# A change to a kernel

A Trainium2 kernel in raw Bass. Each change is traced through the code before it is run; then its result is given, and at the end why.

## The kernel

This version passes the check below. Parts that the changes do not touch are left out, as marked.

~~~python
from contextlib import ExitStack
import concourse.bass as bass
from concourse import mybir
# ... lines 4 to 9 stand in the diff
ACT = mybir.ActivationFunctionType
AX = mybir.AxisListType
P = 128
EPS = 1e-5
class Phase:
    def __init__(self, nc, name):
        self.nc, self.name, self.stack, self.used = nc, name, ExitStack(), []
    def __enter__(self):
        return self
    def __exit__(self, *exc):
        done = self.stack.__exit__(*exc)
        if self.used and exc[0] is None:
            self.nc.clear_and_free_semaphores(self.used)
            self.nc.all_engine_barrier()
        return done
    def sb(self, name, shape, dt=F32):
        return self.stack.enter_context(self.nc.sbuf_tensor(f"{self.name}_{name}", shape, dt))
    def ps(self, name, shape, dt=F32):
        return self.stack.enter_context(self.nc.psum_tensor(f"{self.name}_{name}", shape, dt))
    def sem(self, name):
        self.used.append(self.nc.alloc_semaphore(f"{self.name}_{name}"))
        return self.used[-1]
    def sems(self, name, n):
        return [self.sem(f"{name}{i}") for i in range(n)]
    def block(self):
        return self.stack.enter_context(self.nc.Block())
class Chain:
    def __init__(self, eng, sem, per_tile=0):
        self.eng, self.sem, self.per_tile, self.base, self.n = eng, sem, per_tile, 0, 0
    def at(self, t):
        self.base, self.n = t * self.per_tile, 0
    def __call__(self, ins):
        self.go(ins)
        self.wait(self.n)
    def go(self, ins):
        self.n += 1
        ins.then_inc(self.sem, 1)
    def wait(self, n):
        self.eng.wait_ge(self.sem, self.base + n)
    def end(self):
        assert self.n == self.per_tile, (self.n, self.per_tile)
def tiles(eng, n, stages, ring=2):
    most = max(lag for lag, _ in stages)
    start = -(-(most + ring) // ring) * ring
    stop = start + max(0, (n - 1 - start) // ring) * ring
    def step(s, r):
        for lag, f in stages:
            if not isinstance(s, int) or 0 <= s - lag < n:
                f(s - lag, (r - lag) % ring)
    for s in range(start):
        step(s, s)
    if stop > start:
        with eng.Fori(start // ring, stop // ring) as i:
            for r in range(ring):
                step(i * ring + r, r)
    for s in range(max(start, stop), n + most):
        step(s, s)
def at_least(eng, sem, t, back, scale=1):
    if not isinstance(t, int) or t - back >= 0:
        eng.wait_ge(sem, (t - back + 1) * scale)
def landed(eng, sems, t, j, ring, back=0):
    if not isinstance(t, int) or t - back * ring >= 0:
        eng.wait_ge(sems[j], (t - j + (1 - back) * ring) * (16 // ring))
def landed_n(eng, sems, t, j, ring, n, back=0):
    if not isinstance(t, int) or t - back * ring >= 0:
        eng.wait_ge(sems[j], (t - j + (1 - back) * ring) * (16 * n // ring))
def pair_landed(eng, sems, t, j, n, back=0):
    if not isinstance(t, int) or t >= back:
        k = (j - back) % 2
        eng.wait_ge(sems[k], (t - back - k + 2) * (8 * n))
def layer_norm(v, chain, x, st, mv, rows, waited):
    chain(v.bn_stats(st[0:rows, :], x))
    v.sem_inc(waited, 1)
    chain(v.bn_aggr(mv[0:rows, 0:2], st[0:rows, :]))
    chain(v.tensor_scalar(mv[0:rows, 2:3], mv[0:rows, 1:2], EPS, None, ALU.add))
class Shared:
    pass
def constants(nc, g, top):
    g.ident = top.sb("ident", [P, P])
    g.ones = top.sb("ones", [P, P])
    g.onesb = top.sb("onesb", [P, P], BF16)
    g.before = top.sb("before", [P, P])
    g.upto = top.sb("upto", [P, P], BF16)
    g.after = top.sb("after", [P, P])
    g.count = top.sb("count", [P, P])
    g.pidx = top.sb("pidx", [P, 1])
    g.minus_half = top.sb("minus_half", [P, 64])
    with Phase(nc, "const") as ph:
        wide = ph.sb("wide", [P, P], I32)
        narrow = ph.sb("narrow", [P, 1], I32)
# ... lines 100 to 102 left out
        def _(pool):
            step = Chain(pool, filled)
# ... lines 105 to 107 left out
            step(pool.affine_select(out=g.ident[:, :], in_=g.ident[:, :], compare_op=ALU.not_equal, fill=1.0,
                                    base=0, pattern=[[-1, P]], channel_multiplier=1))
            step(pool.affine_select(out=g.before[:, :], in_=g.before[:, :], compare_op=ALU.is_gt, fill=0.0,
                                    base=0, pattern=[[1, P]], channel_multiplier=-1))
            step(pool.affine_select(out=g.upto[:, :], in_=g.upto[:, :], compare_op=ALU.is_ge, fill=0.0,
                                    base=0, pattern=[[1, P]], channel_multiplier=-1))
            step(pool.affine_select(out=g.after[:, :], in_=g.after[:, :], compare_op=ALU.is_gt, fill=0.0,
                                    base=0, pattern=[[-1, P]], channel_multiplier=1))
            step(pool.iota(wide[:, :], pattern=[[1, P]], base=0, channel_multiplier=0))
            step(pool.iota(narrow[:, :], pattern=[[0, 1]], base=0, channel_multiplier=1))
            step(pool.tensor_copy(g.count[:, :], wide[:, :]))
            step(pool.tensor_copy(g.pidx[:, :], narrow[:, :]))
def index_tables(nc, g, place, recD, recS, edge0, src, dst, attr):
    ET, EP, NH, PAD, ZERO, N = g.ET, g.EP, g.NH, g.PAD, g.ZERO, g.N
# ... lines 122 to 124 left out
    with Phase(nc, "index") as ph:
        keys = ph.sb("keys", [P, 2, ET], I32)
        hi = ph.sb("hi", [P, 2, ET], I32)
        lo = ph.sb("lo", [P, 2, ET], I32)
        keyf = ph.sb("keyf", [P, 2, ET])
        att = ph.sb("att", [P, ET, 8])
        row = ph.sb("row", [P, 2, EP], I32)
        hirow = ph.sb("hirow", [NH, EP], I32)
# ... lines 133 to 143 left out
        same = ph.sb("same", [P, 2, P])
# ... lines 145 to 203 left out
        def _(v):
# ... lines 205 to 207 left out
            step = Chain(v, setup)
            step(v.memset(seen[:, 0, :, :], 0.0))
            v.wait_ge(keyed, 32)
            step(v.tensor_single_scalar(hi[:, :, :], keys[:, :, :], 7, ALU.logical_shift_right))
            step(v.tensor_single_scalar(lo[:, :, :], keys[:, :, :], P - 1, ALU.bitwise_and))
            step(v.tensor_copy(keyf[:, :, :], keys[:, :, :]))
            for n in range(2):
                step(v.tensor_tensor(is_hi[:, n, :, :], hi[:, n, :].unsqueeze(2).to_broadcast([P, ET, NH]),
                                     g.count[:, 0:NH].unsqueeze(1).to_broadcast([P, ET, NH]), ALU.is_equal))
                step(v.tensor_tensor(is_lo[:, n, :, :], lo[:, n, :].unsqueeze(2).to_broadcast([P, ET, P]),
                                     g.count[:, :].unsqueeze(1).to_broadcast([P, ET, P]), ALU.is_equal))
            v.wait_ge(loaded, 48)
            for n in range(2):
                step(v.tensor_single_scalar(hirow[:, :], row[0:NH, n, :], 7, ALU.logical_shift_right))
# ... lines 222 to 236 left out
            step(v.tensor_tensor(incl[:, :, :], incl[:, :, :], total, ALU.subtract))
            for n in range(2):
                first, degree = tab[:, 2 + 2 * n, :], tab[:, 1 + 2 * n, :]
                step(v.tensor_scalar(first, incl[:, n, :], hi_first[:, n:n + 1], None, ALU.add))
                step(v.tensor_copy(degree, total[:, n, :]))
                step(v.tensor_scalar(nodes[:, n, :], first, -ZERO, None, ALU.add))
                step(v.scalar_tensor_tensor(nodes[:, n, :], degree, 0.0, nodes[:, n, :], ALU.is_gt, ALU.mult))
# ... lines 244 to 248 left out
            chain = Chain(v, look_step, 5)
            def take(t, j):
                at_least(v, looked, t, 0)
                chain.at(t)
                at_least(v, look_step, t, 1, 5)
                chain.go(v.tensor_tensor(prod[:, 0:3, :], psL[:, j, 0:3 * P].rearrange("p (c l) -> p c l", l=P),
                                         is_lo[:, 0, t, :].unsqueeze(1).to_broadcast([P, 3, P]), ALU.mult))
                chain.go(v.tensor_tensor(prod[:, 3:5, :], psL[:, 2 + j, 0:2 * P].rearrange("p (c l) -> p c l", l=P),
                                         is_lo[:, 1, t, :].unsqueeze(1).to_broadcast([P, 2, P]), ALU.mult))
                for n in range(2):
                    chain.go(v.scalar_tensor_tensor(same[:, n, :],
                                                    row[:, n, :].rearrange("p (q t) -> p t q", t=ET)[:, t, :],
                                                    keyf[:, n, bass.ds(t, 1)], g.after[:, :], ALU.is_equal, ALU.mult,
                                                    accum_out=earlier[:, t, n:n + 1]))
                chain.wait(2)
                chain.go(v.tensor_reduce(look[:, t, :], prod[:, :, :], AX.X, ALU.add))
                chain.end()
# ... lines 266 to 275 left out
            step(v.tensor_scalar(keyf[:, 1, :], keyf[:, 1, :], float(N - 1), None, ALU.min))
            step(v.tensor_copy(recS[:, :, 0:1], keyf[:, 0, :].unsqueeze(2)))
            step(v.tensor_scalar(keyf[:, 0, :], keyf[:, 0, :], float(N - 1), None, ALU.min))
            step(v.tensor_copy(recD[:, :, 1:2].bitcast(I32), keyf[:, 0, :].unsqueeze(2)))
            step(v.tensor_copy(recD[:, :, 3:4].bitcast(I32), look[:, :, 0:1]))
            step(v.tensor_copy(recS[:, :, 1:2].bitcast(I32), keyf[:, 0, :].unsqueeze(2)))
            step(v.tensor_copy(recS[:, :, 2:3].bitcast(I32), keyf[:, 1, :].unsqueeze(2)))
# ... lines 283 to 287 left out
def gcn_tables(nc, g, top, gammas, betas, Ws, bs):
# ... lines 289 to 291 left out
    G = 4
# ... lines 293 to 303 left out
    with Phase(nc, "gcnt") as ph:
# ... lines 305 to 312 left out
        loaded, transposed, copied, stored, rows, step_done, one, linked, unlinked, weighed, summed, high, low, placed = (
# ... lines 314 to 317 left out
        def _(sp):
# ... lines 319 to 335 left out
            for at in (0, 32):
                sp.dma_start(g.wsum[at:at + 1, :].bitcast(F32), link[:, :].bitcast(F32)).then_inc(placed, 16)
            sp.wait_ge(unlinked, 1)
            for at in (4, 5):
                sp.dma_start(g.wsum[at:at + 1, :].bitcast(F32), unlink[:, :].bitcast(F32)).then_inc(placed, 16)
            sp.wait_ge(low, ET // G)
            for at, part in ((1, 0), (2, 0), (3, 1)):
                sp.dma_start(g.wsum[at:at + 1, :].bitcast(F32), parts[:, part, :].bitcast(F32)).then_inc(placed, 16)
# ... lines 344 to 366 left out
        def _(v):
            step = Chain(v, step_done)
# ... lines 369 to 372 left out
            step(v.scalar_tensor_tensor(g.head[:, :], g.edgeD[:, :, 0], float(g.N), g.head[:, :], ALU.is_lt, ALU.mult))
# ... lines 374 to 379 left out
            for k in range(ET // G):
                v.wait_ge(high, k + 1)
                v.tensor_tensor(parts[:, 1, k * 512:(k + 1) * 512], psW[0:1, k % 2, :],
                                parts[:, 0, k * 512:(k + 1) * 512].bitcast(F32), ALU.subtract).then_inc(low, 1)
def node_rows(g, t):
    return g.N - (g.NT - 1) * P if isinstance(t, int) and t == g.NT - 1 else P
def records_and_stats(nc, g, place, recD, recS, edge0, x, total, square):
    D, NT, ET, R = g.D, g.NT, g.ET, 8
    assert NT in (2 * ET - 1, 2 * ET)
    with Phase(nc, "stats") as ph:
# ... lines 390 to 395 left out
        at = ph.sb("at", [P, R // 2, 2], I32)
# ... lines 397 to 416 left out
        def _(v):
            v.memset(total[:, :], 0.0).then_inc(cleared, 1)
            v.memset(square[:, :], 0.0).then_inc(cleared, 1)
            chain = Chain(v, stat_step, 3)
            def stats(t, j):
# ... lines 422 to 424 left out
                chain.at(t)
                layer_norm(v, chain, xt[0:r, j, :], st[:, j, :], mv[:, j, :], r, waited)
                chain.end()
            def norm(t, j):
# ... lines 429 to 431 left out
                v.tensor_scalar(xn[0:r, j, :], xt[0:r, j, :], mv[0:r, j, 0:1], rstd[0:r, j:j + 1],
                                ALU.subtract, ALU.mult).then_inc(normed, 1)
# ... lines 434 to 447 left out
        def _(pe):
            def add_up(t, j):
                r = node_rows(g, t)
                first, last = isinstance(t, int) and t == 0, isinstance(t, int) and t == NT - 1
                at_least(pe, normed, t, 0)
                pe.matmul(psN[0:1, :], g.ones[0:r, 0:1], xn[0:r, j, :], start=first, stop=last)
                at_least(pe, squared, t, 0)
                mm = pe.matmul(psQ[0:1, :], g.ones[0:r, 0:1], xsq[0:r, j, :], start=first, stop=last)
# ... lines 456 to 458 left out
        def _(pool):
            def scatter(t, j):
                landed_n(pool, stored, t, j, R // 2, 2, 1)
                pool.tensor_copy(at[:, j, :], place[:, :, bass.ds(t, 1)].rearrange("p n o -> p (n o)"))
# ... lines 463 to 466 left out
                for n, (table, rec) in enumerate(((g.recS, rec12), (g.recD, rec4))):
                    pool.indirect_dma_start(table, bass.IndirectOffsetOnAxis(ap=at[:, j, n:n + 1], axis=0),
# ... lines 469 to 482 left out
def gcn_layer(nc, g, layer, source, place, first, total, square, last, rows):
    D, ET, N, R = g.D, g.ET, g.N, 4
    C = D // P
    KW = g.wsum.shape[0]
    L = 2 if first else 0
    with Phase(nc, f"gcn{layer}") as ph:
# ... lines 489 to 501 left out
        idx = ph.sb("idx", [P, R, 1], I32)
        xt = ph.sb("xt", [P, R, D])
        xn = ph.sb("xn", [P, R, D]) if first else xt
# ... lines 505 to 543 left out
        def _(pool):
            def gather(s, j):
                at_least(pool, aggregated if not first else normed, s, R)
                landed(pool, landed_x, s, j, R, 1)
                pool.tensor_copy(idx[:, j, :], g.edgeD[:, tile(s), place:place + 1].bitcast(I32)).then_inc(staged, 1)
# ... lines 549 to 567 left out
            tiles(pool, ET, ([(3, root)] if first else []) + [(0, ahead)], R)
        @block.tensor
        def _(pe):
# ... lines 571 to 580 left out
            def aggregate(s, j):
                if first:
# ... lines 583 to 610 left out
        def _(act):
# ... lines 612 to 639 left out
            tiles(act, ET, [(L + 4, carry)] + ([(1, norm)] if first else []) + [(L + 1, heighten), (L + 1, stage_w)]
                  + ([] if last else [(L + 5, sq_diff)]), R)
        @block.vector
        def _(v):
            step = Chain(v, prep)
# ... lines 645 to 649 left out
            def parts_of(row, at):
                step(v.tensor_copy(vb0[:, at, :], row))
                step(v.tensor_tensor(vb0[:, at + 1, :], row, vb0[:, at, :].bitcast(F32), ALU.subtract))
# ... lines 653 to 656 left out
            def moment_chain():
# ... lines 658 to 660 left out
                step(v.scalar_tensor_tensor(var[:, :], mom[:, 1, :], EPS, sq[:, :], ALU.add, ALU.subtract))
# ... lines 662 to 665 left out
                step(v.tensor_tensor(c[:, :], gb[:, 1, :], sq[:, :], ALU.subtract))
# ... lines 667 to 671 left out
            def lower_weights():
                for h in range(C):
                    v.wait_ge(w_high, h + 1)
                    v.scalar_tensor_tensor(wa_lo[:, h, :], wt[:, h, :], a[:, h:h + 1], wa_hi[:, h, :].bitcast(F32),
                                           ALU.mult, ALU.subtract).then_inc(w_low, 1)
# ... lines 677 to 682 left out
            chain = Chain(v, stat_step, 3)
            def stats(s, j):
                landed(v, landed_x, s, j, R)
                at_least(v, rooted, s, R, 2)
                chain.at(s)
                layer_norm(v, chain, xt[:, j, :], st[:, j, :], mv[:, j, :], P, waited)
                chain.end()
            def lower(s, j):
                at_least(v, high, s, 0)
                at_least(v, projected, s, R)
                v.tensor_tensor(agg_lo[:, j, :, :].rearrange("p c l -> p (c l)"), psA[:, j, :],
                                agg_hi[:, j, :, :].rearrange("p c l -> p (c l)").bitcast(F32), ALU.subtract).then_inc(low, 1)
# ... lines 695 to 698 left out
            def lower_carry(s, j):
                at_least(v, carry_high, s, 0)
                v.tensor_tensor(vb[32:33, :], psZ[0:1, j % 2, :], vb[0:1, :].bitcast(F32), ALU.subtract)\
                    .then_inc(carried, 1)
            def differ(s, j):
# ... lines 704 to 707 left out
                else:
                    at_least(v, squared, s, R)
                    v.scalar_tensor_tensor(diff[:, j, :], psZ[:, j % 2, :], 0.0, bias, ALU.max, ALU.subtract)\
# ... lines 711 to 716 left out
            tiles(v, ET, ([] if last else [(L + 6, add)]) + [(L + 4, lower_carry), (L + 4, differ), (L + 1, lower)]
                  + ([(0, stats)] if first else []), R)
def route(nc, g, x, W_router, b_router, probs):
    D, NT, N, R = g.D, g.NT, g.N, 4
    C = D // P
    X = W_router.shape[1]
    TT = probs.shape[1]
    with Phase(nc, "route") as ph:
        wr = ph.sb("wr", [P, C, X])
        br = ph.sb("br", [P, X])
        idx = ph.sb("idx", [P, R, 1], I32)
# ... lines 728 to 762 left out
        def _(pool):
# ... lines 764 to 766 left out
                pool.tensor_copy(idx[:, j, :], g.node_row[:, 1, bass.ds(t, 1)]).then_inc(staged, 1)
                at_least(pool, staged, t, 0)
                pool.sem_inc(waited, 1)
                pool.indirect_dma_start(gt[:, j, :], None, g.conv[2],
                                        bass.IndirectOffsetOnAxis(ap=idx[:, j, :], axis=0)).then_inc(gathered[j], 16)
            def root(t, j):
                at_least(pool, stat_step, t, 0, 3)
                at_least(pool, normed, t, R)
                pool.tensor_tensor(rstd[:, j:j + 1], mv[:, j, 2:3], g.minus_half[:, 0:1], ALU.pow).then_inc(rooted, 1)
            tiles(pool, NT, [(0, gather), (2, root)], R)
            pool.wait_ge(soft, 5)
            pool.affine_select(out=probs[:, NT - 1, :], in_=probs[:, NT - 1, :], compare_op=ALU.is_ge, fill=-1.0,
                               base=N - 1 - (NT - 1) * P, pattern=[[0, X]], channel_multiplier=-1).then_inc(filled, 1)
        @block.tensor
        def _(pe):
            pe.wait_ge(weights, 32)
            def turn(t, j):
                at_least(pe, normed, t, 0)
                at_least(pe, copied, t, 2)
                for c in range(C):
                    mm = pe.transpose(psT[:, j % 2, c * P:(c + 1) * P], xn[:, j, c * P:(c + 1) * P], g.ident[:, :])
                mm.then_inc(turned, 1)
            def logits(t, j):
                at_least(pe, copied, t, 0)
                at_least(pe, taken, t, 2)
                for c in range(C):
                    mm = pe.matmul(psR[:, j % 2, 0:X], xT[:, j, c * P:(c + 1) * P], wr[:, c, :],
                                   start=(c == 0), stop=(c == C - 1))
                mm.then_inc(routed, 1)
            tiles(pe, NT, [(0, turn), (1, logits)], R)
        @block.scalar
        def _(act):
            def copy(t, j):
                r = node_rows(g, t)
                at_least(act, normed, t, 0)
                act.dma_start(g.xn[bass.ds(t * P, r), :], xn[0:r, j, :]).then_inc(nstored[j], 16)
                at_least(act, turned, t, 0)
                at_least(act, routed, t, R)
                act.copy(xT[:, j, :], psT[:, j % 2, :]).then_inc(copied, 1)
            tiles(act, NT, [(0, copy)], R)
            for j in range(R):
                act.wait_ge(nstored[j], 16 * len(range(j, NT, R)))
            act.wait_ge(shifted, 1)
            act.activation(probs[:, 0:NT, :], probs[:, 0:NT, :], ACT.Exp).then_inc(raised, 1)
        @block.vector
        def _(v):
            chain = Chain(v, stat_step, 3)
            def mix(t, j):
                landed(v, loaded, t, j, R)
                landed(v, gathered, t, j, R)
                at_least(v, rooted, t, R)
                v.tensor_tensor(xt[:, j, :], xt[:, j, :], gt[:, j, :], ALU.add).then_inc(mixed, 1)
                at_least(v, mixed, t, 0)
                chain.at(t)
                layer_norm(v, chain, xt[:, j, :], st[:, j, :], mv[:, j, :], P, waited)
                chain.end()
            def norm(t, j):
                at_least(v, rooted, t, 0)
                at_least(v, turned, t, R)
                landed(v, nstored, t, j, R, 1)
                v.tensor_scalar(xn[:, j, :], xt[:, j, :], mv[:, j, 0:1], rstd[:, j:j + 1],
                                ALU.subtract, ALU.mult).then_inc(normed, 1)
            def take(t, j):
                at_least(v, routed, t, 0)
                if isinstance(t, int) and t == 0:
                    v.wait_ge(weights, 32)
                v.tensor_tensor(probs[:, t, :], psR[:, j % 2, 0:X], br[:, :], ALU.add).then_inc(taken, 1)
            tiles(v, NT, [(0, mix), (1, norm), (3, take)], R)
            step = Chain(v, soft)
            v.wait_ge(taken, NT)
            live = probs[:, 0:NT, :]
            step(v.tensor_reduce(most[:, 0:NT], live, AX.X, ALU.max))
            v.tensor_tensor(live, live, most[:, 0:NT].unsqueeze(2).to_broadcast([P, NT, X]), ALU.subtract)\
                .then_inc(shifted, 1)
            v.wait_ge(raised, 1)
            step(v.tensor_reduce(whole[:, 0:NT], live, AX.X, ALU.add))
            step(v.reciprocal(whole[:, 0:NT], whole[:, 0:NT]))
            step(v.tensor_tensor(live, live, whole[:, 0:NT].unsqueeze(2).to_broadcast([P, NT, X]), ALU.mult))
            step(v.memset(probs[:, NT:TT, :], -1.0))
def choose(nc, g, probs, K, upto_tile, in_tile):
# ... lines 847 to 853 stand in the diff
        turned = ph.sb("turned", [P, J, P])
        count = ph.sb("count", [P, 1])
# ... lines 856 to 865 stand in the diff
        above = ph.sb("above", [P, TT, X], BF16)
        equal = ph.sb("equal", [P, TT, X], BF16)
        rank = ph.sb("rank", [P, TT, X])
        starts = ph.sb("starts", [P, X, TT])
        marks = ph.sb("marks", [P, J, P])
        psB = ph.ps("psB", [P, 2, 512])
        psC = ph.ps("psC", [P, 512])
        psW = ph.ps("psW", [P, 5, 512])
        turned_pe, turned_sb, setup, tried, totalled, step_done, spread, ready = (
            ph.sem(n) for n in ("turned_pe", "turned_sb", "setup", "tried", "totalled", "step", "spread", "ready"))
        summed, summed_sb, prefixed, marked, marks_pe, marks_sb, stored, final = (
            ph.sem(n) for n in ("summed", "summed_sb", "prefixed", "marked", "marks_pe", "marks_sb", "stored",
                                "final"))
        block = ph.block()
        assert J % G == 0 and TT * X % 512 == 0
        W = TT * X // 512
        @block.tensor
        def _(pe):
            for k in range(J // G):
                if k >= 2:
                    pe.wait_ge(turned_sb, k - 1)
                for m in range(G):
                    mm = pe.transpose(psB[:, k % 2, m * P:(m + 1) * P],
                                      flat[:, (k * G + m) * P:(k * G + m + 1) * P], g.ident[:, :])
                mm.then_inc(turned_pe, 1)
            def total(b, j):
                at_least(pe, tried, b, 0)
                pe.matmul(psC[:, 0:1], same_expert[:, :, :].rearrange("p q e -> p (q e)"), count[:, :],
                          start=True, stop=True).then_inc(totalled, 1)
            tiles(pe, BITS + 1, [(0, total)])
            for k in range(2):
                pe.wait_ge(ready, 1)
                pe.transpose(psB[:, 0, k * P:(k + 1) * P], both[:, k:k + 1].to_broadcast([P, P]), g.ident[:, :])\
                    .then_inc(spread, 1)
            pe.wait_ge(marked, 1)
            for n, mask in enumerate((equal, above)):
                pe.wait_ge(marked, n + 1)
                m = mask[:, :, :].rearrange("p t e -> p (t e)")
                for k in range(W):
                    mm = pe.matmul(psW[:, k, :], g.onesb[:, :], m[:, k * 512:(k + 1) * 512], start=True, stop=True)
                mm.then_inc(summed, 1)
                if n == 0:
                    pe.wait_ge(summed_sb, 1)
                    for k in range(W):
                        mm = pe.matmul(psW[:, k, :], g.upto[:, :], m[:, k * 512:(k + 1) * 512], start=True, stop=True)
                    mm.then_inc(prefixed, 1)
            m = above[:, :, :].rearrange("p t e -> p (t e)")
            for k in range(J // G):
                if k >= 2:
                    pe.wait_ge(marks_sb, k - 1)
                for h in range(G):
                    at = (k * G + h) * P
                    mm = pe.matmul(psB[:, k % 2, h * P:(h + 1) * P], m[:, at:at + P], g.upto[:, :], start=True, stop=True)
                mm.then_inc(marks_pe, 1)
        @block.scalar
        def _(act):
            for k in range(J // G):
                act.wait_ge(turned_pe, k + 1)
                act.copy(turned[:, k * G:(k + 1) * G, :].rearrange("p j l -> p (j l)"), psB[:, k % 2, :])\
                    .then_inc(turned_sb, 1)
            for n in range(2):
                act.wait_ge(summed, n + 1)
                for k in range(W):
                    ins = act.copy(in_tile[:, :, k * (512 // X):(k + 1) * (512 // X)],
                                   psW[:, k, :].rearrange("p (t e) -> p e t", e=X))
                ins.then_inc(summed_sb, 1)
                if n == 0:
                    act.wait_ge(final, 1)
            for k in range(J // G):
                act.wait_ge(marks_pe, k + 1)
                act.copy(marks[:, k * G:(k + 1) * G, :].rearrange("p j l -> p (j l)"), psB[:, k % 2, :])\
                    .then_inc(marks_sb, 1)
        @block.sync
        def _(sp):
            table = g.marks.rearrange("(j p) k l -> p j k l", p=P)
            sp.wait_ge(turned_sb, J // G)
            sp.dma_start(table[:, :, 1, :], turned[:, :, :]).then_inc(stored, 16)
            sp.wait_ge(marks_sb, J // G)
            sp.dma_start(table[:, :, 0, :], marks[:, :, :]).then_inc(stored, 16)
            sp.wait_ge(stored, 32)
        @block.vector
        def _(v):
# ... lines 948 to 972 stand in the diff
            v.wait_ge(spread, 2)
            init(v.tensor_copy(bound[:, :], psB[:, 0, 0:X]))
            init(v.tensor_copy(left[:, :], psB[:, 0, P:P + X]))
            wide = [P, TT, X]
            init(v.tensor_tensor(equal[:, :, :], probs[:, :, :], bound[:, :].unsqueeze(1).to_broadcast(wide), ALU.is_equal))
            v.sem_inc(marked, 1)
            init(v.tensor_tensor(above[:, :, :], probs[:, :, :], bound[:, :].unsqueeze(1).to_broadcast(wide), ALU.is_gt))
            init(v.memset(starts[:, :, :], 1.0))
            init(v.memset(starts[:, :, 0:1], 0.0))
            em = lambda a: a[:, :, :].rearrange("p e t -> p (e t)")
            v.wait_ge(summed_sb, 1)
            init(v.tensor_tensor_scan(em(upto_tile), em(starts), em(in_tile), 0.0, ALU.mult, ALU.add))
            init(v.tensor_tensor(upto_tile[:, :, :], upto_tile[:, :, :], in_tile[:, :, :], ALU.subtract))
            v.wait_ge(prefixed, 1)
            T = 512 // X
            for k in range(W):
                init(v.tensor_tensor(rank[:, k * T:(k + 1) * T, :], psW[:, k, :].rearrange("p (t e) -> p t e", e=X),
                                     upto_tile[:, :, k * T:(k + 1) * T].rearrange("p e t -> p t e"), ALU.add))
            init(v.tensor_tensor(rank[:, :, :], rank[:, :, :], left[:, :].unsqueeze(1).to_broadcast(wide), ALU.is_le))
            init(v.tensor_tensor(rank[:, :, :], rank[:, :, :], equal[:, :, :], ALU.mult))
            init(v.tensor_tensor(above[:, :, :], above[:, :, :], rank[:, :, :], ALU.add))
            v.sem_inc(final, 1)
            v.sem_inc(marked, 1)
            v.wait_ge(summed_sb, 2)
            init(v.tensor_tensor_scan(em(upto_tile), em(starts), em(in_tile), 0.0, ALU.mult, ALU.add))
def slot_rows(nc, g, K, upto_tile, in_tile, tile_of, rest, row):
    X, TT = upto_tile.shape[1], upto_tile.shape[2]
    Q = tile_of.shape[1]
    S = K // Q
    with Phase(nc, "slots") as ph:
        slot_i = ph.sb("slot_i", [P, Q], I32)
        slot = ph.sb("slot", [P, Q])
        expert = ph.sb("expert", [P, X])
        expert_i = ph.sb("expert_i", [P, X], I32)
        found = ph.sb("found", [P, X, TT])
        begun, found_step = ph.sem("begun"), ph.sem("found_step")
        block = ph.block()
        @block.gpsimd
        def _(pool):
            begin = Chain(pool, begun)
            begin(pool.iota(slot_i[:, :], pattern=[[S, Q]], base=0, channel_multiplier=1))
            begin(pool.tensor_copy(slot[:, :], slot_i[:, :]))
            begin(pool.iota(expert_i[:, :], pattern=[[1, X]], base=0, channel_multiplier=0))
            begin(pool.tensor_copy(expert[:, :], expert_i[:, :]))
        @block.vector
        def _(v):
            step = Chain(v, found_step)
            v.wait_ge(begun, 4)
            for q in range(Q):
                step(v.tensor_scalar(found[:, :, :], upto_tile[:, :, :], slot[:, q:q + 1], None, ALU.is_le))
                step(v.tensor_reduce(tile_of[:, q, :], found[:, :, :], AX.X, ALU.add))
                step(v.tensor_tensor(found[:, :, :], found[:, :, :], in_tile[:, :, :], ALU.mult))
                step(v.tensor_reduce(rest[:, q, :], found[:, :, :], AX.X, ALU.add))
                step(v.tensor_scalar(rest[:, q, :], rest[:, q, :], -1.0, slot[:, q:q + 1], ALU.mult, ALU.add))
                step(v.scalar_tensor_tensor(row[:, q, :], tile_of[:, q, :], float(X), expert[:, :], ALU.mult, ALU.add))
def experts(nc, g, K, tile_of, rest, row, W_up, b_up, W_down, b_down):
    D, R, Q, X = g.D, 4, tile_of.shape[1], tile_of.shape[2]
    C = D // P
    GR = X // W_up.shape[0]
    F = W_up.shape[2]
    S = K // Q
    M = -(-F // P)
    FULL = F // P
    width = [min(P, F - m * P) for m in range(M)]
    U = 3
    L = 2 * Q + 2
    B = 4
    BM = -(-M // B)
    batch = [range(k * BM, min(M, (k + 1) * BM)) for k in range(B)]
    raws = [[0] * B, 0, 0]
    for k in range(B):
        raws[1 + k % 2] += 2 if M > FULL and batch[k][-1] == M - 1 else 1
        raws[0][k] = raws[1 + k % 2]
    assert S * Q == K and Q <= B and GR == R and C % 2 == 0 and M > FULL
    with Phase(nc, "experts") as ph:
        row_i = ph.sb("row_i", [P, R, Q], I32)
        mk = ph.sb("mk", [P, 2, Q, 2 * P])
        junk = ph.sb("junk", [P, P])
        place = ph.sb("place", [P, R, Q])
        gate = ph.sb("gate", [P, R, Q])
        token = ph.sb("token", [P, R, Q])
        token_i = ph.sb("token_i", [P, R, Q], I32)
# ... lines 1055 to 1064 left out
        x_hi = ph.sb("x_hi", [P, C, K], F32R)
        x_lo = ph.sb("x_lo", [P, C, K], F32R)
        hid = ph.sb("hid", [P, 4, K])
        hid_hi = ph.sb("hid_hi", [P, M, K], F32R)
        hid_lo = ph.sb("hid_lo", [P, M, K], F32R)
# ... lines 1070 to 1141 left out
        def _(pe):
# ... lines 1143 to 1151 left out
            def up(e, j):
# ... lines 1153 to 1156 left out
                for m in range(M):
                    if m >= U:
                        pe.wait_ge(activated, e * M + m - U + 1)
                    acc, cols = psU[0:width[m], m % U, 0:K], slice(m * P, m * P + width[m])
# ... lines 1161 to 1185 left out
        def _(act):
# ... lines 1187 to 1204 left out
            def activate(e, j):
                for m in range(M):
# ... lines 1207 to 1212 left out
                    act.activation(hid_hi[0:width[m], m, :], psU[0:width[m], m % U, 0:K], ACT.Silu,
                                   bias=bup[0:width[m], bass.ds(e // GR, 1), m])
                    act.activation(hid[0:width[m], n, :], psU[0:width[m], m % U, 0:K], ACT.Silu,
# ... lines 1216 to 1218 left out
        def _(v):
            chain = Chain(v, located, L)
            outs = Chain(v, out_step, 2 * Q)
# ... lines 1222 to 1224 left out
            def prepare(e, j):
                if j == 0:
                    for c in range(C):
                        v.wait_ge(up_high, e * (C // GR) + c + 1)
                        v.tensor_tensor(up_lo[:, c, :], up_raw[:, c, :], up_hi[:, c, :], ALU.subtract)\
                            .then_inc(up_low, 1)
            def locate(e, j):
                chain.at(e)
# ... lines 1233 to 1235 left out
                for q in range(Q):
                    chain(v.tensor_scalar(junk[0:S, :], mk[0:S, j % 2, q, 0:P], rest[0:S, q, bass.ds(e, 1)], 0.0,
                                          ALU.is_le, ALU.add, accum_out=place[0:S, j, q:q + 1]))
                    chain(v.scalar_tensor_tensor(junk[0:S, :], g.count[0:S, :], place[0:S, j, q:q + 1],
                                                 mk[0:S, j % 2, q, P:2 * P], ALU.is_equal, ALU.mult,
                                                 accum_out=gate[0:S, j, q:q + 1]))
                chain(v.scalar_tensor_tensor(token[0:S, j, :], tile_of[0:S, :, bass.ds(e, 1)].rearrange("p q o -> p (q o)"),
                                             float(P), place[0:S, j, :], ALU.mult, ALU.add))
                chain(v.tensor_copy(token_i[0:S, j, :], token[0:S, j, :]))
                chain.end()
            def weigh(e, j):
                k = j % 2
                outs.at(e)
# ... lines 1249 to 1254 left out
                outs.end()
            def lower_parts(e, j):
                for k in range(B):
                    if k < Q:
                        v.wait_ge(x_high, e * Q + k + 1)
                        v.tensor_tensor(x_lo[:, :, k * S:(k + 1) * S],
                                        psT[:, (j * Q + k) % 2, 0:C * S].rearrange("p (c s) -> p c s", c=C),
                                        x_hi[:, :, k * S:(k + 1) * S], ALU.subtract).then_inc(x_low, 1)
                    ms = slice(batch[k][0], batch[k][-1] + 1)
                    v.wait_ge(dn_high, e * B + k + 1)
                    v.tensor_tensor(dn_lo[:, ms, :], dn_raw[:, k % 2, 0:len(batch[k]), :], dn_hi[:, ms, :],
                                    ALU.subtract).then_inc(dn_low, 1)
            def split(e, j):
                for m in range(M):
                    n, w = (j * M + m) % 4, width[m]
                    v.wait_ge(activated, e * M + m + 1)
                    v.tensor_tensor(hid_lo[0:w, m, :], hid[0:w, n, :], hid_hi[0:w, m, :], ALU.subtract)\
                        .then_inc(hid_low, 1)
            tiles(v, X, [(0, stage), (2, prepare), (2, lower_parts), (1, locate), (3, weigh), (2, split)], R)
def attention_scores(nc, g, H, Wqkv, bqkv, score, value):
    D, ET = g.D, g.ET
    C, R, DK = D // P, 2, g.D // H
    with Phase(nc, "score") as ph:
# ... lines 1278 to 1282 left out
        idx = ph.sb("idx", [P, R, 2], I32)
# ... lines 1284 to 1314 left out
        def _(pool):
            pool.wait_ge(edges, 16)
            def gather(t, j):
                at_least(pool, normed, t, R)
                landed_n(pool, gathered, t, j, R, 2, 1)
                pool.tensor_copy(idx[:, j, :], g.edgeS[:, t, 1:3].bitcast(I32)).then_inc(staged, 1)
# ... lines 1321 to 1370 left out
        def _(v):
            v.wait_ge(weights, 96)
            v.wait_ge(edges, 16)
            for n in range(3):
                v.wait_ge(w_high, n + 1)
                ins = v.tensor_tensor(w_lo[:, n, :, :], raw[:, n * C:(n + 1) * C, :], w_hi[:, n, :, :], ALU.subtract)
            ins.then_inc(w_low, 1)
            chain = Chain(v, stat_step, 5)
            scores = Chain(v, score_step, SS)
            def stats(t, j):
                landed_n(v, gathered, t, j, R, 2)
                at_least(v, rooted, t, R)
                chain.at(t)
# ... lines 1384 to 1389 left out
                chain.end()
            def norm(t, j):
                at_least(v, rooted, t, 0)
                at_least(v, turned, t, R, 2)
                for n in range(2):
                    ins = v.tensor_scalar(xn[:, j, n, :], xt[:, j, n, :], mv[:, j, n, 0:1], rstd[:, j, n:n + 1],
                                          ALU.subtract, ALU.mult)
                ins.then_inc(normed, 1)
            def lower(t, j):
                at_least(v, high, t, 0)
                v.tensor_tensor(x_lo[:, j, :, :], psT[:, :, :], x_hi[:, j, :, :], ALU.subtract).then_inc(low, 1)
            def take(t, j):
                scores.at(t)
# ... lines 1403 to 1410 left out
                scores(v.tensor_scalar(dots[:, :], dots[:, :], float(DK) ** -0.5, None, ALU.mult))
# ... lines 1412 to 1414 left out
                scores.end()
            tiles(v, ET, [(4, take), (2, lower), (1, norm), (0, stats)], R)
def attention_weights(nc, g, H, score):
    ET, EP = g.ET, g.EP
    G = 4
    BIG = 1e30
    with Phase(nc, "weigh") as ph:
# ... lines 1422 to 1430 left out
        turned, copied, shifted, raised, step_done, totalled, back, keys = (
            ph.sem(n) for n in ("turned", "copied", "shifted", "raised", "step", "totalled", "back", "keys"))
# ... lines 1433 to 1438 left out
        def _(pe):
# ... lines 1440 to 1445 left out
            for n, rows in enumerate((a, c)):
                pe.wait_ge(raised if n == 0 else totalled, 1)
# ... lines 1448 to 1458 left out
        def _(v):
            step = Chain(v, step_done)
# ... lines 1461 to 1469 left out
            step(v.tensor_tensor(a[:, :], a[:, :], c[:, :], ALU.subtract))
# ... lines 1471 to 1474 left out
            v.sem_inc(totalled, 1)
# ... lines 1476 to 1478 left out
def attention_rows(nc, g, H, Wo, bo, weight, value):
    D, ET, R = g.D, g.ET, 4
    C = D // P
    with Phase(nc, "mixv") as ph:
# ... lines 1483 to 1486 left out
        same = ph.sb("same", [P, R, P])
# ... lines 1488 to 1553 left out
        def _(v):
# ... lines 1555 to 1559 left out
            v.tensor_tensor(w_lo[:, :, :], wt[:, :, :], w_hi[:, :, :], ALU.subtract).then_inc(w_low, 1)
# ... lines 1561 to 1581 left out
            def lower(s, j):
                at_least(v, high, s, 0)
                v.tensor_tensor(agg_lo[:, j, :, :], agg[:, j, :, :], agg_hi[:, j, :, :], ALU.subtract).then_inc(low, 1)
# ... lines 1585 to 1588 left out
            tiles(v, ET, [(5, lower), (6, add_bias), (3, carry), (1, compare), (0, weigh)], R)
def top_two(nc, g, out, router_w, w1, b1, w2, b2, cap):
    D, NT, N, R, S = g.D, g.NT, g.N, 16, 4
# ... lines 1592 to 1598 left out
    with Phase(nc, "two") as ph:
# ... lines 1600 to 1612 left out
        idx = ph.sb("idx", [P, S, 1], I32)
# ... lines 1614 to 1693 left out
        def _(pe):
# ... lines 1695 to 1711 left out
            def rank(t, j):
                at_least(pe, pick_step, t, 0, PICK)
                at_least(pe, scale_step, t, 1, SCALE)
                first = isinstance(t, int) and t == 0
                if first:
# ... lines 1717 to 1720 left out
                pe.matmul(psR[:, 0:X], g.upto[:, :], chosen[:, j % S, :], start=first, stop=True,
# ... lines 1722 to 1744 left out
        def _(act):
            act.wait_ge(parts, 2)
            act.dma_start(b1x[:, :], b1parts[:, :, :]).then_inc(placed, 16)
            for k, part in enumerate((b2_hi, b2_hi, b2_lo)):
                act.dma_start(b2x[k * X:(k + 1) * X, :].bitcast(F32), part[:, :].bitcast(F32)).then_inc(placed, 16)
# ... lines 1750 to 1773 left out
        def _(v):
            v.tensor_copy(afterb[:, :], g.after[:, :]).then_inc(begun, 1)
            prep = Chain(v, prepared)
# ... lines 1777 to 1779 left out
            prep(v.tensor_tensor(b1rest[:, :], b1row[:, :], b1parts[:, 0, 0:HID], ALU.subtract))
            prep(v.tensor_copy(b1parts[:, 1, 0:HID], b1rest[:, :]))
            prep(v.tensor_tensor(b1parts[:, 2, 0:HID], b1rest[:, :], b1parts[:, 1, 0:HID], ALU.subtract))
            v.sem_inc(parts, 1)
            prep(v.tensor_scalar(b2_hi[:, :], b2t[:, :], 0.5, None, ALU.mult))
            prep(v.scalar_tensor_tensor(b2_lo[:, :], b2t[:, :], 0.5, b2_hi[:, :], ALU.mult, ALU.subtract))
            v.sem_inc(parts, 1)
            prep(v.tensor_scalar(w2_hi[:, :, :], w2t[:, :, :], 0.5, None, ALU.mult))
            v.scalar_tensor_tensor(w2_lo[:, :, :], w2t[:, :, :], 0.5, w2_hi[:, :, :], ALU.mult, ALU.subtract)\
                .then_inc(halved, 1)
            chain = Chain(v, stat_step, 3)
            picks = Chain(v, pick_step, PICK)
            scales = Chain(v, scale_step, SCALE)
            def stats(t, j):
                landed(v, gathered, t, j, R)
                at_least(v, rooted, t, S, 2)
                chain.at(t)
                layer_norm(v, chain, xt[:, j, :], st[:, j % S, :], mv[:, j % S, :], P, waited)
                chain.end()
            def pick(t, j):
# ... lines 1800 to 1803 left out
                picks.at(t)
# ... lines 1805 to 1807 left out
                picks.go(v.tensor_tensor(gap[:, k, :], top8[:, k, 0:1], top8[:, k, 1:2], ALU.subtract))
                picks(v.max_index(at8[:, k, :], top8[:, k, :], logit))
                picks(v.tensor_tensor(picked[:, k, :, :], g.count[:, 0:X].unsqueeze(1).to_broadcast([P, 2, X]),
                                      at8[:, k, 0:2].unsqueeze(2).to_broadcast([P, 2, X]), ALU.is_equal))
                picks.go(v.tensor_tensor(chosen[:, k, :], picked[:, k, 0, :], picked[:, k, 1, :], ALU.add))
                picks.go(v.tensor_tensor(more[:, k, :], picked[:, k, 0, :], picked[:, k, 1, :], ALU.subtract))
                picks.end()
            def scale(t, j):
# ... lines 1816 to 1818 left out
                scales.at(t)
# ... lines 1820 to 1824 left out
                scales(v.scalar_tensor_tensor(weight[:, k, :], psR[:, 0:X], float(cap), share[:, k, :],
                                              ALU.is_le, ALU.mult))
                whole = scaled[:, k, HID:HID + X]
                scales.go(v.tensor_copy(scaled[:, k, HID:HID + X].bitcast(F32R), weight[:, k, :]))
                scales.go(v.tensor_copy(scaled[:, k, HID + 2 * X:HID + K3].bitcast(F32R), weight[:, k, :]))
                scales.go(v.tensor_tensor(scaled[:, k, 0:HID].rearrange("p (e f) -> p e f", f=F),
                                          hid[:, k, :].rearrange("p (e f) -> p e f", f=F),
                                          weight[:, k, :].unsqueeze(2).to_broadcast([P, X, F]), ALU.mult))
                scales.end()
                v.wait_ge(scale_step, t * SCALE + 3)
                v.tensor_tensor(scaled[:, k, HID + X:HID + 2 * X], weight[:, k, :], whole, ALU.subtract)\
                    .then_inc(weight_low, 1)
            def lower(t, j):
                at_least(v, scaled_copied, t, 0)
                at_least(v, combined, t, S)
                v.tensor_tensor(h_lo[:, j % S, :, :].rearrange("p c l -> p (c l)"), psS[:, 0:HC * P],
                                h_hi[:, j % S, :, :].rearrange("p c l -> p (c l)"), ALU.subtract).then_inc(scaled_low, 1)
# ... lines 1842 to 1845 left out
            tiles(v, NT, [(11, finish), (7, scale), (9, lower), (5, pick), (0, stats)], R)
def program(nc, x, src, dst, edge_attr_8, out, **w):
# ... lines 1848 to 1867 left out
    with Phase(nc, "all") as top:
        constants(nc, g, top)
        g.node_row = top.sb("node_row", [P, 2, g.NH], I32)
        with Phase(nc, "gnn0") as mid:
            total = mid.sb("total", [P, g.D])
            square = mid.sb("square", [P, g.D])
            with Phase(nc, "records") as sub:
                place = sub.sb("place", [P, 2, g.ET], I32)
# ... lines 1876 to 1886 left out
        TT = -(-g.NT // (4 * Q)) * 4 * Q
        K = g.N // X
        with Phase(nc, "ffn0") as mid:
            parts = -(-K // P)
            tile_of, rest, row = (mid.sb(n, [P, parts, X]) for n in ("tile_of", "rest", "row"))
            with Phase(nc, "probs") as sub:
# ... lines 1893 to 1896 left out
                choose(nc, g, probs, K, upto_tile, in_tile)
                slot_rows(nc, g, K, upto_tile, in_tile, tile_of, rest, row)
            experts(nc, g, K, tile_of, rest, row, w["L0_ffn_W_up"], w["L0_ffn_b_up"], w["L0_ffn_W_down"], w["L0_ffn_b_down"])
# ... lines 1900 to 1928 left out
~~~

## The check

Each version is built for the chip and then run in the instruction-level simulator with its race detector on. The run must end, and the outputs must be finite and agree with the reference within bounds. A version can fail by a data race, a semaphore race, a deadlock, NaN or inf, wrong values, a read of memory that it has not written, or a refusal by the build. The simulator fills memory that was never written with NaN and refuses most reads of bytes that still belong to an earlier tile.

## Change 1, to the kernel above

~~~diff
--- before.py
+++ after.py
@@ -4,6 +4,7 @@
 F32 = mybir.dt.float32
 BF16 = mybir.dt.bfloat16
 I32 = mybir.dt.int32
+I16 = mybir.dt.int16
 U32 = mybir.dt.uint32
 F32R = mybir.dt.float32r
 ALU = mybir.AluOpType
@@ -847,7 +848,8 @@
     TT, X = probs.shape[1], probs.shape[2]
     Q = P // X
     J = TT // Q
-    BITS = 30
+    BITS, HALF = 30, 15
+    TOP = 1 << HALF
     G = 4
     flat = probs[:, :, :].rearrange("p t e -> p (t e)")
     with Phase(nc, "choose") as ph:
@@ -856,10 +858,15 @@
         out = ph.sb("out", [P, J * P], BF16)
         peers = ph.sb("peers", [P, X])
         same_expert = ph.sb("same_expert", [P, Q, X])
-        best = ph.sb("best", [P, 1], I32)
-        cand = ph.sb("cand", [P, 1], I32)
-        bit = ph.sb("bit", [P, 1], I32)
-        keep = ph.sb("keep", [P, 1], I32)
+        upper = ph.sb("upper", [P, J * P], I16)
+        lower = ph.sb("lower", [P, J * P], I16)
+        inside = ph.sb("inside", [P, J * P], I16)
+        wide_key = ph.sb("wide_key", [P, J * P])
+        tie = ph.sb("tie", [P, 2], I32)
+        best = ph.sb("best", [P, 2])
+        cand = ph.sb("cand", [P, 1])
+        base = ph.sb("base", [P, 1])
+        keep = ph.sb("keep", [P, 1])
         both = ph.sb("both", [P, 2])
         bound = ph.sb("bound", [P, X])
         left = ph.sb("left", [P, X])
@@ -948,25 +955,35 @@
             init = Chain(v, setup)
             init(v.tensor_reduce(peers[:, :], g.ident[:, :].rearrange("p (q e) -> p e q", e=X), AX.X, ALU.add))
             init(v.tensor_copy(same_expert[:, :, :], peers[:, :].unsqueeze(1).to_broadcast([P, Q, X])))
-            init(v.memset(best[:, :], 0))
-            init(v.memset(bit[:, :], 1 << (BITS - 1)))
             v.wait_ge(turned_sb, J // G)
-            chain = Chain(v, step_done, 4)
+            chain = Chain(v, step_done, 3)
             values = turned[:, :, :].rearrange("p j l -> p (j l)")
-            def attempt(b, j):
-                chain.at(b)
-                chain(v.tensor_tensor(cand[:, :], best[:, :], bit[:, :], ALU.bitwise_or))
-                v.tensor_scalar(out[:, :], values, cand[:, :].bitcast(F32), 0.0, ALU.is_ge, ALU.add,
-                                accum_out=count[:, :]).then_inc(tried, 1)
-                at_least(v, totalled, b, 0)
-                chain(v.scalar_tensor_tensor(keep[:, :], psC[:, 0:1], float(K), bit[:, :], ALU.is_ge, ALU.mult))
-                chain.go(v.tensor_tensor(best[:, :], best[:, :], keep[:, :], ALU.bitwise_or))
-                chain(v.tensor_single_scalar(bit[:, :], bit[:, :], 1, ALU.logical_shift_right))
-                chain.end()
-            tiles(v, BITS, [(0, attempt)])
-            v.tensor_scalar(out[:, :], values, best[:, :].bitcast(F32), 0.0, ALU.is_gt, ALU.add,
+            init(v.tensor_single_scalar(upper[:, :], values.bitcast(I32), HALF, ALU.logical_shift_right))
+            init(v.tensor_single_scalar(lower[:, :], values.bitcast(I32), TOP - 1, ALU.bitwise_and))
+            def search(part, found, first):
+                init(v.memset(cand[:, :], float(TOP // 2)))
+                for b in range(HALF):
+                    n, bit = first + b, float(1 << (HALF - 1 - b))
+                    chain.at(n)
+                    v.tensor_scalar(out[:, :], part[:, :], cand[:, :], 0.0, ALU.is_ge, ALU.add,
+                                    accum_out=count[:, :]).then_inc(tried, 1)
+                    chain.go(v.tensor_single_scalar(base[:, :], cand[:, :], -bit if b == HALF - 1 else -bit / 2, ALU.add))
+                    v.wait_ge(totalled, n + 1)
+                    chain(v.tensor_scalar(keep[:, :], psC[:, 0:1], float(K), bit, ALU.is_ge, ALU.mult))
+                    chain(v.tensor_tensor(cand[:, :], base[:, :], keep[:, :], ALU.add))
+                    chain.end()
+                init(v.tensor_copy(best[:, found:found + 1], cand[:, :]))
+            search(upper, 0, 0)
+            init(v.tensor_scalar(wide_key[:, :], upper[:, :], best[:, 0:1], float(TOP), ALU.subtract, ALU.mult))
+            init(v.tensor_tensor(wide_key[:, :], wide_key[:, :], lower[:, :], ALU.add))
+            init(v.tensor_scalar(inside[:, :], wide_key[:, :], -1.0, float(TOP - 1), ALU.max, ALU.min))
+            search(inside, 1, HALF)
+            init(v.tensor_copy(tie[:, :], best[:, :]))
+            init(v.tensor_single_scalar(tie[:, 0:1], tie[:, 0:1], HALF, ALU.logical_shift_left))
+            init(v.tensor_tensor(tie[:, 0:1], tie[:, 0:1], tie[:, 1:2], ALU.bitwise_or))
+            v.tensor_scalar(out[:, :], values, tie[:, 0:1].bitcast(F32), 0.0, ALU.is_gt, ALU.add,
                             accum_out=count[:, :]).then_inc(tried, 1)
-            init(v.tensor_copy(both[:, 0:1], best[:, :].bitcast(F32)))
+            init(v.tensor_copy(both[:, 0:1], tie[:, 0:1].bitcast(F32)))
             v.wait_ge(totalled, BITS + 1)
             init(v.tensor_scalar(both[:, 1:2], psC[:, 0:1], -1.0, float(K), ALU.mult, ALU.add))
             v.sem_inc(ready, 1)
~~~

### Trace

1. Hunks in order.
 - The alias `I16` is added.
 - `BITS = 30` becomes `BITS, HALF = 30, 15`, with `TOP = 32768`.
 - The I32 scratch `best`, `cand`, `bit`, `keep` goes. New are int16 `upper`, `lower`, `inside` and F32 `wide_key`, each `J*P` wide. Small tiles `tie` [P,2] I32 and F32 `best` [P,2], `cand`, `base`, `keep` are also new.
 - The 30-step bit search on float patterns becomes two 15-step searches over int16 halves. The semaphores are `setup`, `step_done` (3 per trip, not 4), `tried` and `totalled`; the PSUM is `psC`. `both[:,0:1]` now comes from `tie`.

2. Semaphore counts. PE runs `tiles(pe, BITS + 1, [(0, total)])`, which is 31 matmuls, each behind `at_least(pe, tried, b, 0)`. The vector side increments `tried` 15 times for n=0..14, 15 times for n=15..29, and once for the final count, which makes 31. The waits are `v.wait_ge(totalled, n + 1)`, from 1 through 30, then `BITS + 1` = 31. The counts agree, so no wait starves.

3. `chain` per trip: `chain.go` makes n=1. The keep op makes n=2 and waits base+2, which covers `base` as well. The cand op makes n=3 and waits base+3. `chain.end()` asserts 3 == 3. At n=15, `at` sets base 45, equal to the 15*3 already issued. The removed trip's waits on `bit` and `best` go with those buffers.

4. Do `cand`, `count`, `out` or `psC` race? `cand` is read by the trial and by the `base` op, and is overwritten after `totalled` (PE waited for the trial) and after `chain` waited n=2 (`base` done). `count` is rewritten only after `totalled` shows that the matmul finished. The next matmul into `psC` waits for a `tried` issued after the keep op that read `psC` had been waited for. `out` is rewritten after the same round trip. Everything here is ordered by printed waits.

5. Bisection arithmetic. It starts at cand=16384. At b=0, bit=16384, so base=16384-8192=8192 and cand becomes 8192 or 24576, the correct next trials. A middle trip, b=7, has bit=128 and base=cand-64. At b=14, bit=1, base=cand-1, and cand ends as the greatest passing value, in 0..32767. All of this is exact in fp32.

6. The second stage. `wide_key` is (upper-best)*32768 + lower. A difference of 0 gives lower, in 0..32767. A difference of +1 gives at least 32768, clamped to 32767. A difference of -1 gives at most -1, clamped to -1. Rounding beyond 2^24 cannot change a clamp. `tie` rebuilds upper<<15 | lower. For non-negative floats below 2.0 the method is right.

7. Are all elements of `values` non-negative? `route` ends with `step(v.memset(probs[:, NT:TT, :], -1.0))`, and its Pool block fills the last tile's absent rows by `affine_select(... fill=-1.0 ...)`. PE transposes every column of `flat`, J*P = TT*X of them, so the pads reach `turned`. Before, `values >= cand` was a float compare, and -1.0 never passed.

8. What does a pad become now? -1.0 is 0xBF800000. A logical shift right by 15 gives 0x17F00 = 98048, which needs 17 bits, while `upper` is int16. The Trainium skill's page on DVE scalar operands and raw-bit mode says that raw bits pass through and that for 16-bit streams the low 16 bits are written back. That leaves 0x7F00 = 32512. 1.0 is 0x3F800000, and >>15 is also 0x7F00. So the pad takes the key of probability 1.0. A saturating write would give 32767, larger still. Only a sign-carrying shift with saturation (-33024 to -32768) would keep pads at the bottom, and the op is `logical_shift_right`. `lower` of a pad is 0.

9. Does any later line remove the pads? `inside` is built from the same `upper`, and no mask is applied. So every count for a trial at or below 32512 is inflated by the pads of that expert. The inflation is TT*P - N, and TT is rounded up to a multiple of 4Q. N and X are not printed, but an unconditional memset over `NT:TT` indicates NT < TT.

10. Effect if the pads number at least K. Every trial up to 32512 passes, so `best[:,0]` is at least 32512 and `tie` is at least 1.0. If the pads are fewer than K, the threshold rises to where only about K-pads real values stand at or above it.

11. Is this repaired by the tie count? The final `out` uses float `values` > tie, so pads are excluded there and `left` = K - real values above. But `equal` selects only probs exactly equal to `bound`, which are few or none. `above` then holds fewer than K tokens per expert. The threshold is certainly too high.

12. Downstream: `upto_tile` ends below K for the expert. In `slot_rows`, a slot numbered at or past that total satisfies `upto_tile <= slot` for all TT tiles, so `tile_of` = TT and row = TT*X + e. `choose` views the table as `"(j p) k l -> p j k l"` with J*P = TT*X rows, so that row lies past its end. The fetch by `row_i` in `experts` is in left-out lines, so a bounds check there cannot be seen. Printed indirect gathers, such as the one in `route`, carry none. `token` = TT*P + place would also exceed N.

13. Remaining places. `tie`, `best` and `inside` are each written and waited for through `init` before being read. Both columns of `best` are filled before `tensor_copy(tie, best)`. `both[:,0:1]` follows from `tie`. int16 stream operands with an fp32 [P,1] scalar are legal by the same skill page. Whether the builder accepts an I32-in, I16-out shift, the Trainium skill does not say. The SBUF growth is 10 bytes per element of J*P, and no total can be formed from the printed lines.

14. Weighing. Synchronisation and bisection close. The fault is the pad's sign bit being dropped in `upper`, which is the same on every schedule. Its first visible effect should be slots without a token, whose row index TT*X+e runs past the marks table, before any output is compared. If that gather is clipped by an unseen line, wrong values follow instead. The forecast is an out-of-bounds access, with wrong values as the close alternative.

Verdict before the run: it reads memory that it has not written, or goes out of bounds (chance of passing: 22 in 100).

### Result

The version was refused by the build.

~~~text
AssertionError: tensor_scalar: the bit-vector op pair op0=logical_shift_right, op1=bypass needs in0 and out of the same dtype, got in0 dt.int32 and out dt.int16 (the compiler back end: "TSP bitVec op cannot do cast, so input/output dtype must match")
  line 1943, in kernel: program(nc, out=out, **args)
  line 1914, in program: choose(nc, g, probs, K, upto_tile, in_tile)
  line 953, in choose: @block.vector
  line 961, in _: init(v.tensor_single_scalar(upper[:, :], values.bitcast(I32), HALF, ALU.logical_shift_right))
~~~

## Trying a fix

The message rejects the pair `logical_shift_right`, `bypass`: input int32, output int16, because a bit-vector op cannot cast. It names the `upper` shift. The next line, `lower` with `bitwise_and`, has the same pair of dtypes and would be refused next. Step 13 left this question open. The change brought in both lines; the shift and the or on `tie` keep int32 throughout. Each result can be formed in int32 and narrowed by a copy. `wide_key`, four bytes wide and idle until the first search ends, can hold it. A plain copy would keep the pad fault of step 8: -1.0 shifts to 98048, beyond int16. Raising pads to 0.0 before the shift gives key 0, below every trial, since trials start at 1.

~~~diff
--- before.py
+++ after.py
@@ -959,6 +959,10 @@
             chain = Chain(v, step_done, 3)
             values = turned[:, :, :].rearrange("p j l -> p (j l)")
-            init(v.tensor_single_scalar(upper[:, :], values.bitcast(I32), HALF, ALU.logical_shift_right))
-            init(v.tensor_single_scalar(lower[:, :], values.bitcast(I32), TOP - 1, ALU.bitwise_and))
+            key_bits = wide_key[:, :].bitcast(I32)
+            init(v.tensor_single_scalar(key_bits, values.bitcast(I32), TOP - 1, ALU.bitwise_and))
+            init(v.tensor_copy(lower[:, :], key_bits))
+            init(v.tensor_single_scalar(wide_key[:, :], values, 0.0, ALU.max))
+            init(v.tensor_single_scalar(key_bits, key_bits, HALF, ALU.logical_shift_right))
+            init(v.tensor_copy(upper[:, :], key_bits))
             def search(part, found, first):
                 init(v.memset(cand[:, :], float(TOP // 2)))
~~~

Both bit operations now keep int32, and the copies narrow values of at most 32767, which fp32 and int16 hold exactly. Pads give zero in both halves, so neither search counts them. Each new instruction goes through `init`, so reuse of `wide_key` is ordered and no other semaphore count moves. No space is added. The remaining risks are the 10 bytes per element that the change itself added and another dtype rule that the first refusal hid. Chance of passing: 84 in 100.

The patched version passed the check.

The run confirms that the patched lines pass the build and the check; it was not run on a chip. The patch cures the fault for the check and keeps both 15-step searches, at the price of three more vector instructions, each waited for. No run tested the `ALU.max` line alone, so the pad fault of step 8 is not proven. That `lower` "would be refused next" was not run either. The printed code shows no other place to mend.

## Why change 1 failed

The rule that decides the case is the one the builder's message gives, quoting the compiler back end: a bit-vector op converts nothing, so its input and output must have one dtype. A change of dtype belongs in a copy or an arithmetic op.

Before the change, `best`, `cand`, `bit` and `keep` were all `I32`. The OR and the shift on them stayed within one dtype, and the trial only viewed `cand` through `bitcast(F32)`. The ops there that crossed dtypes were no bit-vector ops: `keep` from `psC` was a compare and a multiply, and the trial into the BF16 `out` was a compare and an add.

On a chip. The build refuses this version, so no program exists and nothing reaches a chip.

The trace in hindsight. Step 13 stopped short. It held the deciding point, whether the builder accepts an I32-in, I16-out shift, and passed on. The Trainium skill's page on scalar operands and raw-bit mode says that bit-vector mode passes raw bits, so no conversion takes place. The printed code pointed the same way: its integer shifts and masks, such as `hi` from `keys`, stay I32 to I32, and where a dtype changes, it is in a copy, an arithmetic op or a compare.

Step 8 took the narrowing as legal and worked out its low 16 bits. The arithmetic (98048, 32512) is right, but no run shows a pad with that key, so the pad fault of steps 8 to 11 is not proven, nor is the "certainly too high" of step 11. The patched version cannot have it, since its pads are raised to 0.0 before the shift. The out-of-bounds forecast of steps 12 and 14 rested on that later effect, while a refusal by the build comes before anything runs; step 14 therefore named the wrong outcome.

To carry over. When a change writes a shift or bitwise result into a tile of another dtype, compare the input and output dtypes of that op: per the builder's message they must match, so keep the bit operation in one dtype and convert in a separate op, such as a copy.
